# A change to a kernel

A Trainium2 kernel in raw Bass. Each change is traced through the code before it is run; then its result is given, and at the end why.

## The inputs

From the reference program:

~~~python
kernel_name = 'mk_macaron_d1_jaxref_r8_69a2a2'
_drawn_inputs = setup_inputs
def setup_inputs(seed: int=0):
    np.random.seed(seed)
    _w = jnp.asarray
    def _L0_attn_setup():
        import jax, jax.numpy as jnp
        import numpy as np
        COSINE_SIM_SCALE = 8.0
        LN_EPS = 1e-05
        HEADS = 8
        def _l2norm(t, eps=1e-12):
            return t * jax.lax.rsqrt(jnp.sum(t * t, axis=-1, keepdims=True) + eps)
        key = jax.random.key(seed)
        k1, k2, k3 = jax.random.split(key, 3)
        b, n, dim = (2, 256, 128)
        inner = 64
        return {'x': jax.random.normal(k1, (b, n, dim), dtype=jnp.float32), 'ln_w': jnp.ones((dim,), dtype=jnp.float32), 'ln_b': jnp.zeros((dim,), dtype=jnp.float32), 'w_qkv': jax.random.normal(k2, (dim, 3 * inner), dtype=jnp.float32) * 0.02, 'w_out': jax.random.normal(k3, (inner, dim), dtype=jnp.float32) * 0.02}
    _L0_attn_in = _L0_attn_setup()
    def _L0_ffn_setup():
        import jax, jax.numpy as jnp
        import numpy as np
        TEMPERATURE = 0.5
        CAPACITY_FACTOR = 1.25
        TOP_K = 1
        key = jax.random.key(seed)
        ks = jax.random.split(key, 5)
        B, S, D, H, E = (4, 256, 128, 256, 8)
        s = 0.02
        return {'x': jax.random.normal(ks[0], (B, S, D), jnp.float32), 'gate_w': jax.random.normal(ks[1], (E, D), jnp.float32) * s, 'gate_b': jnp.zeros((E,), jnp.float32), 'rms_w': jnp.ones((E,), jnp.float32), 'w1': jax.random.normal(ks[2], (E, D, H), jnp.float32) * s, 'b1': jnp.zeros((E, H), jnp.float32), 'w2': jax.random.normal(ks[3], (E, H, D), jnp.float32) * s, 'b2': jnp.zeros((E, D), jnp.float32)}
    _L0_ffn_in = _L0_ffn_setup()
    _d = {'L0_attn_x': _L0_attn_in['x'], 'L0_attn_ln_w': _L0_attn_in['ln_w'], 'L0_attn_ln_b': _L0_attn_in['ln_b'], 'L0_attn_w_qkv': _L0_attn_in['w_qkv'], 'L0_attn_w_out': _L0_attn_in['w_out'], 'L0_ffn_gate_w': _L0_ffn_in['gate_w'], 'L0_ffn_gate_b': _L0_ffn_in['gate_b'], 'L0_ffn_rms_w': _L0_ffn_in['rms_w'], 'L0_ffn_w1': _L0_ffn_in['w1'], 'L0_ffn_b1': _L0_ffn_in['b1'], 'L0_ffn_w2': _L0_ffn_in['w2'], 'L0_ffn_b2': _L0_ffn_in['b2']}
    _x0 = _d['L0_attn_x']
    _d['L0_attn_x'] = jax.random.normal(jax.random.fold_in(jax.random.key(seed), 1), (2, 1024, 128), dtype=_x0.dtype)
    del _x0
    return _d
def setup_inputs(seed=0):
    import zlib
    import numpy as np
    out = dict(_drawn_inputs(seed))
    spreads = {'L0_attn_ln_w': (1.0, 0.6),
     'L0_attn_ln_b': (0.0, 0.8),
     'L0_ffn_gate_b': (0.0, 0.8),
     'L0_ffn_rms_w': (1.0, 0.6),
     'L0_ffn_b1': (0.0, 0.1),
     'L0_ffn_b2': (0.0, 0.1)}
    factors = {'L0_attn_w_qkv': 4.813, 'L0_attn_w_out': 4.617, 'L0_ffn_gate_w': 8.0}
    for name, (base, spread) in spreads.items():
        noise = np.random.default_rng([zlib.crc32(name.encode()), seed]).standard_normal(out[name].shape)
        drawn = base * np.exp(spread * noise) if base else spread * noise
        out[name] = jnp.asarray(drawn.astype(out[name].dtype))
    for name, factor in factors.items():
        out[name] = (out[name] * factor).astype(out[name].dtype)
    return out
~~~

## The kernel

This version passes the check below. Parts that the changes do not touch are left out, as marked.

~~~python
from contextlib import ExitStack
import concourse.bass as bass
import numpy as np
from concourse import mybir
from concourse.alu_op_type import AluOpType as ALU
P = 128
BATCH, SEQ, DIM = 2, 1024, 128
TOKENS = BATCH * SEQ
TILES = TOKENS // P
GROUP_TILES = 4
GROUP = GROUP_TILES * P
GROUPS = TOKENS // GROUP
EXPERTS, HIDDEN = 8, 256
CHUNKS = EXPERTS * HIDDEN // P
# ... lines 15 to 18 left out
RING = 4
VECTOR_ROUNDS = ((1, 2, 5, 7, 11, 13, 15), (1, 3, 6, 7, 12, 13, 15))
HEADS, HEAD_DIM = 8, 8
INNER = HEADS * HEAD_DIM
QUADS = 2
ROW = 32
# ... lines 25 to 28 left out
S_SETS = 3
# ... lines 30 to 32 left out
Q_GROUPS = SEQ // GROUP
# ... lines 34 to 42 left out
BANK_H, BANK_Y, BANK_LN, BANK_YT, BANK_GATE = 0, 4, 5, 5, 7
# ... lines 44 to 48 left out
def score_items(q_group):
    full = [[(kt, 0, GROUP, 0)] for kt in range(GROUP_TILES * q_group)]
# ... lines 51 to 53 left out
def build(nc, x, ln_w, ln_b, w_qkv, w_out, gate_w, gate_b, rms_w, w1, b1, w2, b2, out):
    f32, f32r, f16 = mybir.dt.float32, mybir.dt.float32r, mybir.dt.float16
# ... lines 56 to 61 left out
    with ctx:
        def sb(name, shape, dt=f32):
            return ctx.enter_context(nc.sbuf_tensor(name, shape, dt))
        def sem(name):
            return ctx.enter_context(nc.semaphore(name))
        x_sb = sb("x_sb", [P, TILES, DIM])
        xT_hi = sb("xT_hi", [P, TOKENS], f32r)
        xT_lo = sb("xT_lo", [P, TOKENS], f32r)
        xf = sb("xf", [P, 2, GROUP])
        w_raw = sb("w_raw", [P, 2 * CHUNKS * P])
        w1_raw, w2_raw = w_raw[:, 0:CHUNKS * P], w_raw[:, CHUNKS * P:2 * CHUNKS * P]
# ... lines 73 to 76 left out
        h = sb("h", [P, RING, GROUP])
        h_hi = sb("h_hi", [P, RING, GROUP], f32r)
        h_lo = sb("h_lo", [P, RING, GROUP], f32r)
        yT = sb("yT", [P, GROUP])
# ... lines 81 to 88 left out
        ident16 = sb("ident16", [P, P], f16)
# ... lines 90 to 98 left out
        logits = sb("logits", [P, GROUP_TILES, EXPERTS])
        gate_tmp = sb("gate_tmp", [P, GROUP_TILES, EXPERTS])
        gate_ms = sb("gate_ms", [P, GROUP_TILES])
        gate_rms = sb("gate_rms", [P, GROUP_TILES])
        gate_max = sb("gate_max", [P, GROUP_TILES])
        gate_tanh = sb("gate_tanh", [P, GROUP_TILES, EXPERTS])
        gate_sum = sb("gate_sum", [P, GROUP_TILES])
        gate_half = sb("gate_half", [P, GROUP_TILES])
        sq = sb("sq", [P, GROUP_TILES, 2 * INNER])
        ss = sb("ss", [P, GROUP_TILES, 2 * HEADS])
        seed = sb("seed", [P, GROUP_TILES, 2 * HEADS], mybir.dt.int32)
        rnorm = sb("rnorm", [P, GROUP_TILES, 2 * HEADS])
        newton = sb("newton", [P, GROUP_TILES, 2 * HEADS])
        qk_raw = sb("qk_raw", [P, GROUP_TILES, 2 * INNER])
        qkn = sb("qkn", [P, 2, GROUP_TILES * HEADS, HEAD_DIM])
# ... lines 114 to 121 stand in the diff
        rden = sb("rden", [P, GROUP_TILES, 4])
        o_tok = sb("o_tok", [P, GROUP_TILES, INNER])
        o_feat = sb("o_feat", [INNER, GROUP])
        ps = ctx.enter_context(nc.psum_tensor("ps", [P, 8, GROUP], f32))
        x_in = [sem(f"x_in{g}") for g in range(GROUPS)]
        small_in, b2_in, rows_in, wqkv_in, wout_in = (sem(n) for n in ("small_in", "b2_in", "rows_in", "wqkv_in", "wout_in"))
        w1_in = [sem(f"w1_in{k}") for k in range(WEIGHT_PARTS)]
        w2_in = [sem(f"w2_in{k}") for k in range(WEIGHT_PARTS)]
        out_stored = sem("out_stored")
        const_self, const_ready = sem("const_self"), sem("const_ready")
        small_t, cols_ready = sem("small_t"), sem("cols_ready")
        w1_hi_ready, w1_ready = sem("w1_hi_ready"), sem("w1_ready")
        w2_hi_ready, w2_ready = sem("w2_hi_ready"), sem("w2_ready")
        bn_done, mv_done, var_done, rstd_done, xn_done, ln_t, xf_done = (
            [sem(f"{n}_{kind}") for kind in ("ffn", "att")]
            for n in ("bn_done", "mv_done", "var_done", "rstd_done", "xn_done", "ln_t", "xf_done"))
        hi_done, xT_ready = sem("hi_done"), sem("xT_ready")
        gate_mm, gate_logits_done, gate_self, gate_rms_done, gate_shifted, gate_tanh_done, gate_ready = (
            sem(n) for n in ("gate_mm", "gate_logits_done", "gate_self", "gate_rms_done", "gate_shifted", "gate_tanh_done",
                             "gate_ready"))
        up_done, gelu_done, h_hi_done, split_done, down_done = (
            sem(n) for n in ("up_done", "gelu_done", "h_hi_done", "split_done", "down_done"))
        y_evac, y_t, resid = sem("y_evac"), sem("y_t"), sem("resid")
# ... lines 145 to 152 stand in the diff
        steps = []
        for u, (b, qg, quad) in enumerate(units):
            items = score_items(qg)
            for k, item in enumerate(items):
                for pair in range(2):
                    steps.append(dict(unit=u, b=b, qg=qg, quad=quad, pair=pair, item=item, first=(k == 0),
                                      last=(k == len(items) - 1), local=k,
                                      diagonal=any(kt >= GROUP_TILES * qg for kt, *_ in item)))
        masks_until, n_masks = [], 0
        for st in steps:
            n_masks += len(st["item"]) if st["diagonal"] else 0
            masks_until.append(n_masks)
        quad_steps = len(steps) // 2
        quads_until_unit = [max(i for i, st in enumerate(steps) if st["unit"] == u) // 2 + 1 for u in range(len(units))]
# ... lines 167 to 170 left out
        jobs = [(u0 + 1, "rows", 0), (u0 + 2, "q_stack", LAST - 1), (u0 + 3, "k_stack", LAST - 1),
                (u1 + 1, "rows", 1), (u1 + 2, "features", 1), (u1 + 3, "project", 1),
                (u1 + 4, "ln", LAST), (u1 + 5, "qk", LAST), (u1 + 6, "v", LAST), (u2 + 4, "rows", 2),
                (u2 + 5, "q_stack", LAST), (u2 + 6, "k_stack", LAST)]
        for u in range(3, len(units) - 1):
            at = last_quad[u] + 1
            jobs.append((at, "rows", u))
# ... lines 178 to 182 left out
        jobs += [(quad_steps, "rows", u), (quad_steps, "features", u), (quad_steps, "project", u)]
        assert len({at for at, *_ in jobs}) == len(jobs) - 2
        job_number = {(kind, arg): n for n, (_, kind, arg) in enumerate(jobs)}
# ... lines 186 to 192 left out
        def rounded_until(layer, F, c):
            first, second = (len(chunks) for chunks in VECTOR_ROUNDS)
            here = sum(i <= c for i in VECTOR_ROUNDS[layer])
            return first * F + here if layer == 0 else second * F + (first - second) * GROUPS + here
        def ffn_groups(eng, layer, group):
            group(0)
            if layer == 0:
                for g in range(1, GROUPS - 1):
                    group(g)
            else:
                with eng.Fori(1, GROUPS - 1) as g:
                    group(g)
            group(GROUPS - 1)
        def schedule(layer, first, last):
# ... lines 207 to 212 stand in the diff
                done = NEWTON_OPS * p + 4 * step
                if done:
                    eng.wait_ge(newton_done, done)
                eng.tensor_tensor(newton[:, :, :], rnorm[:, :, :], rnorm[:, :, :], ALU.mult).then_inc(newton_done, 1)
                eng.wait_ge(newton_done, done + 1)
                eng.tensor_tensor(newton[:, :, :], newton[:, :, :], ss[:, :, :], ALU.mult).then_inc(newton_done, 1)
                eng.wait_ge(newton_done, done + 2)
                eng.tensor_scalar(newton[:, :, :], newton[:, :, :], -0.5, 1.5, ALU.mult, ALU.add).then_inc(newton_done, 1)
                eng.wait_ge(newton_done, done + 3)
                eng.tensor_tensor(rnorm[:, :, :], rnorm[:, :, :], newton[:, :, :], ALU.mult).then_inc(newton_done, 1)
        def low_features(eng, g):
            part = ds(g * GROUP, GROUP)
            eng.tensor_tensor(xT_lo[:, part], xf[:, FFN, :], xT_hi[:, part].bitcast(f32), ALU.subtract).then_inc(xT_ready, 1)
        def unit_vectors(eng, p):
            if p < LAST:
                eng.wait_ge(qkv_copied, p + 1)
            else:
                eng.wait_ge(job_emptied, job_number["qk", p] + 1)
# ... lines 231 to 233 left out
            for which in range(2):
                eng.tensor_tensor(
# ... lines 236 to 238 left out
                    .to_broadcast([P, GROUP_TILES, HEADS, HEAD_DIM]), ALU.mult).then_inc(qkn_done, 1)
        def high_parts():
            return ((q_stack[:, :, 0:2 * HEAD_DIM].rearrange("p h (a d) -> p h a d", a=2), 0),
                    (k_stack[:, :, :].rearrange("p h (a b d) -> p h a b d", a=2, b=2)[:, :, :, 0, :], 1))
        def twice(which):
            return qkn[:, which, :, :].unsqueeze(2).to_broadcast([P, GROUP_TILES * HEADS, 2, HEAD_DIM])
        def low_parts(eng, p):
            eng.wait_ge(hi16_done, 2 * p + 2)
            for stack, which, at in ((q_stack, 0, 2 * HEAD_DIM), (k_stack, 1, HEAD_DIM)):
                eng.tensor_tensor(stack[:, :, at:at + HEAD_DIM], qkn[:, which, :, :], stack[:, :, 0:HEAD_DIM],
# ... lines 249 to 251 left out
        def _(sp):
            w1_v = w1.rearrange("e d h -> d e h")
            w2_v = w2.rearrange("e (c p) d -> p (e c) d", p=P)
            sp.dma_start(x_sb[:, 0:4, :], x_d[:, 0:4, :]).then_inc(x_in[0], 16)
            def load_w1(k):
                sp.dma_start(w1_raw[:, PART * k:PART * k + PART].rearrange("d (e h) -> d e h", e=2),
                             w1_v[:, 2 * k:2 * k + 2, :]).then_inc(w1_in[k], 16)
            def load_w2(k):
                sp.dma_start(w2_raw[:, PART * k:PART * k + PART].rearrange("p (c d) -> p c d", c=4),
                             w2_v[:, 4 * k:4 * k + 4, :]).then_inc(w2_in[k], 16)
            load_w1(0)
            sp.dma_start(small[0:CHUNKS, :], b1.rearrange("e (c p) -> (e c) p", p=P)).then_inc(small_in, 16)
            sp.dma_start(small[CHUNKS:CHUNKS + 1, :], ln_w.unsqueeze(0)).then_inc(small_in, 16)
            sp.dma_start(small[CHUNKS + 1:CHUNKS + 2, :], ln_b.unsqueeze(0)).then_inc(small_in, 16)
            sp.dma_start(small[CHUNKS + 2:SMALL, :], gate_w).then_inc(small_in, 16)
            sp.dma_start(b2_sb[:, :], b2).then_inc(b2_in, 16)
            load_w2(0)
            load_w1(1)
            load_w2(1)
            load_w1(2)
            sp.dma_start(gate_b_row[:, :], gate_b.partition_broadcast(P)).then_inc(rows_in, 16)
            sp.dma_start(rms_w_row[:, :], rms_w.partition_broadcast(P)).then_inc(rows_in, 16)
            load_w2(2)
            load_w1(3)
            load_w2(3)
            for g in range(1, GROUPS):
# ... lines 278 to 294 stand in the diff
                    sp.wait_ge(resid, GROUP_TILES * GROUPS + t1)
                    sp.dma_start(out_d[:, t0:t1, :], x_sb[:, t0:t1, :]).then_inc(out_stored, 16)
            sp.wait_ge(out_stored, 16 * (GROUPS + 1))
        @block.tensor
        def _(pe):
            def ln_transpose(kind, n, others):
                at_start = isinstance(n, int) and n == 0 and kind == FFN
                if not at_start:
                    pe.wait_ge(xn_done[kind], GROUP_TILES * n + GROUP_TILES)
                pe.wait_ge(xf_done[kind], n)
                pe.wait_ge(xf_done[1 - kind], others)
                for i in range(GROUP_TILES):
                    if at_start:
                        pe.wait_ge(xn_done[kind], i + 1)
                    m = pe.transpose(ps[:, BANK_LN, P * i:P * i + P], xn[:, kind, i, :], ident[:, :])
                m.then_inc(ln_t[kind], 1)
            def gate_product(F):
                pe.wait_ge(xf_done[FFN], F + 1)
                pe.wait_ge(gate_logits_done, F)
                for i in range(GROUP_TILES):
                    m = pe.matmul(ps[:, BANK_GATE, EXPERTS * i:EXPERTS * i + EXPERTS], xf[:, FFN, P * i:P * i + P],
                                  cols[:, COL_GATE:COL_GATE + EXPERTS], start=True, stop=True)
                m.then_inc(gate_mm, 1)
            def up(F, c, g):
# ... lines 319 to 321 left out
                bank = ps[:, BANK_H + c % RING, :]
                w = slice(P * c, P * c + P)
                cols_g = ds(g * GROUP, GROUP)
                pe.matmul(bank, w1_hi[:, w], xT_hi[:, cols_g], start=True, stop=False)
                pe.matmul(bank, w1_hi[:, w], xT_lo[:, cols_g], start=False, stop=False)
                pe.matmul(bank, w1_lo[:, w], xT_hi[:, cols_g], start=False, stop=True).then_inc(up_done, 1)
            def down(F, c):
                pe.wait_ge(split_done, CHUNKS * F + c + 1)
                if isinstance(F, int) and F == 0 and c % 4 == 0:
                    pe.wait_ge(w2_ready, c // 4 + 1)
                w = slice(P * c, P * c + P)
                y = ps[:, BANK_Y, :]
# ... lines 334 to 336 left out
            def y_transposes(F, bank=BANK_YT, ln_groups=GROUPS, att_groups=LAST):
                pe.wait_ge(y_evac, F + 1)
                if bank == BANK_LN:
# ... lines 340 to 344 left out
                for i in range(GROUP_TILES):
                    m = pe.transpose(ps[:, bank, P * i:P * i + P], yT[:, P * i:P * i + P], ident[:, :])
                m.then_inc(y_t, 1)
            def ffn_group(layer, g):
# ... lines 349 to 353 left out
                for c in range(CHUNKS):
                    if c:
                        down(F, c)
                    if c + LAG < CHUNKS:
                        if layer == 0 and g == 0 and (c + LAG) % 4 == 0:
                            pe.wait_ge(w1_ready, (c + LAG) // 4 + 1)
# ... lines 360 to 365 left out
                        if layer or not first:
                            pe.wait_ge(y_evac, F)
                        down(F, 0)
                        if not first:
                            y_transposes(F - 1, ln_groups=F + 1, att_groups=g - 1 if operands else LAST)
                    if layer == 1 and first and c in (2, 4, 6):
                        fill(len(jobs) - 4 + c // 2)
                    if c == at["gate_product"]:
                        if operands and g >= 3:
                            pe.wait_ge(kT_done, g - 2)
                        if operands and g >= 2:
                            pe.wait_ge(qkv_copied, g - 1)
                        if layer == 1 and first:
                            pe.wait_ge(job_emptied, len(jobs))
# ... lines 380 to 386 stand in the diff
                        if layer or not first:
                            pe.wait_ge(resid, GROUP_TILES * F)
                        ln_transpose(FFN, F + 1, max(g - 1, 0) if layer == 0 else LAST)
                    if operands and g >= 2 and c == at["qk_transpose"]:
                        stack_transposes(g - 2)
                    if operands and g >= 1 and c == at["att_transpose"]:
                        pe.wait_ge(resid, GROUP_TILES * F)
                        ln_transpose(ATT, g - 1, min(g + 2, GROUPS))
                    if operands and g >= 1 and c == at["att_qkv"]:
                        qkv_products(g - 1)
            def qkv_products(p):
                if p == 0:
                    pe.wait_ge(wqkv_in, 16)
                pe.wait_ge(xf_done[ATT], p + 1)
                if p == LAST - 1:
                    pe.wait_ge(qT_done, p)
                else:
                    pe.wait_ge(gate_logits_done, p + 2)
                    pe.wait_ge(qT_done, p)
                    pe.wait_ge(kT_done, p)
                for i in range(GROUP_TILES):
                    m = pe.matmul(ps[:, qkv_banks(p)[i // 2], 192 * (i % 2):192 * (i % 2) + 192], xf[:, ATT, P * i:P * i + P],
                                  wqkv_sb[:, :], start=True, stop=True)
                m.then_inc(qkv_mm, 1)
            def transpose_stack(stack, bank):
                dst = ps[:, bank, :].bitcast(f16)
                for quad in range(QUADS):
                    for i in range(GROUP_TILES):
                        src = stack[:, HEADS * i + 4 * quad:HEADS * i + 4 * quad + 4, :].rearrange("p h r -> p (h r)")
                        m = pe.transpose(dst[:, GROUP * quad + P * i:GROUP * quad + P * i + P], src, ident16[:, :])
                return m
            def stack_transposes(p):
                pe.wait_ge(stack_done, 2 * p + 2)
                pe.wait_ge(qkv_copied, p + 1)
                pe.wait_ge(gate_logits_done, p + 3)
                pe.wait_ge(qT_done, p)
                pe.wait_ge(kT_done, p)
                transpose_stack(q_stack, BANK_QT)
                transpose_stack(k_stack, BANK_KT).then_inc(stack_t, 1)
            def scores(s):
# ... lines 427 to 440 stand in the diff
                st = steps[s]
                bank = output_bank(st["unit"])
                if st["first"] and st["unit"] == 0:
                    pe.wait_ge(kT_done, LAST - 1)
                if st["first"] and st["unit"] == 1:
                    pe.wait_ge(resid, GROUP_TILES * GROUPS)
                if st["first"] and st["unit"] > 1:
                    pe.wait_ge(job_emptied, sum(at < k for at, *_ in jobs))
                if st["diagonal"]:
                    pe.wait_ge(mask_done, masks_until[s + 1])
                else:
                    pe.wait_ge(exp_done, s + 2)
                for n, (kt, q0, width, at) in enumerate(st["item"]):
                    for j in range(4):
                        m = pe.matmul(ps[ROW * j:ROW * j + ROW, bank, q0:q0 + width],
                                      v_ones[:, SEQ // P * st["b"] + kt, 4 * st["quad"] + j, :],
                                      probs[:, (s + j // 2) % P_SLOTS, j % 2, at:at + width],
                                      start=(st["first"] and n == 0), stop=(st["last"] and n == len(st["item"]) - 1))
                m.then_inc(pv_done, 1)
            def fill(n):
                _, kind, arg = jobs[n]
                bank = ps[:, job_bank(n), :]
                if n:
                    pe.wait_ge(job_emptied, n)
                tiles = [slice(P * i, P * i + P) for i in range(GROUP_TILES)]
                if kind in ("q_stack", "k_stack"):
                    pe.wait_ge(stack_done, 2 * arg + 2)
                    m = transpose_stack(q_stack if kind == "q_stack" else k_stack, job_bank(n))
                elif kind in ("ln", "ffn_ln"):
                    norm = ATT if kind == "ln" else FFN
                    pe.wait_ge(xn_done[norm], GROUP_TILES * (LAST + 1 if kind == "ln" else GROUPS + 1))
                    for i, tile in enumerate(tiles):
                        m = pe.transpose(bank[:, tile], xn[:, norm, i, :], ident[:, :])
                elif kind == "qk":
                    for tile in tiles:
                        m = pe.matmul(bank[:, tile], xf[:, ATT, tile], wqkv_sb[:, 0:2 * INNER], start=True, stop=True)
                elif kind == "v":
                    for i, tile in enumerate(tiles):
                        m = pe.matmul(bank[:, INNER * i:INNER * i + INNER], xf[:, ATT, tile],
                                      wqkv_sb[:, 2 * INNER:3 * INNER], start=True, stop=True)
                elif kind == "rows":
                    pe.wait_ge(o_copied, arg + 1)
                    for tile in tiles:
                        m = pe.transpose(bank[:, tile], oT[:, tile], ident[:, :])
                elif kind == "features":
                    for i, tile in enumerate(tiles):
                        m = pe.transpose(bank[0:INNER, tile], o_tok[:, i, :], ident[:, :])
                elif kind == "project":
                    for tile in tiles:
                        m = pe.matmul(bank[:, tile], o_feat[:, tile], wout_sb[:, :], start=True, stop=True)
                m.then_inc(job_filled, 1)
            pe.wait_ge(const_self, 1)
            for _ in range(WARM_UP):
                pe.matmul(ps[:, BANK_H + RING - 1, 0:P], ones[:, :], ones[:, :], start=True, stop=True)
            pe.wait_ge(const_ready, 1)
            pe.wait_ge(small_in, 64)
            pe.transpose(ps[:, BANK_GATE, 0:SMALL], small[:, :], ident[0:SMALL, 0:SMALL])
            pe.wait_ge(b2_in, 16)
            pe.matmul(ps[:, BANK_GATE, COL_B2:COL_B2 + 1], b2_sb[:, :], ones[0:EXPERTS, 0:1],
                      start=True, stop=True).then_inc(small_t, 1)
            ln_transpose(FFN, 0, 0)
            pe.wait_ge(xT_ready, 1)
            pe.wait_ge(w1_ready, 1)
            for c in range(LAG):
                up(0, c, 0)
            ffn_groups(nc.tensor, 0, lambda g: ffn_group(0, g))
            pe.wait_ge(qT_done, 2)
            pe.wait_ge(wout_in, 16)
            next_job = 0
            for k in range(quad_steps + PV_LAG):
                if k < quad_steps:
# ... lines 512 to 520 stand in the diff
                        if s < S_SETS:
                            if s == 1:
                                pe.wait_ge(gelu_done, CHUNKS * GROUPS)
                            else:
                                pe.wait_ge(qkv_copied, LAST)
                                pe.wait_ge(y_evac, GROUPS)
                                pe.wait_ge(xf_done[FFN], GROUPS)
                        scores(s)
                    if k == 0:
                        y_transposes(LAST, BANK_YT_LAST)
                if k >= PV_LAG:
                    if k == quad_steps + PV_LAG - 1:
                        pe.wait_ge(xT_ready, GROUPS + 1)
                        for c in range(LAG):
                            pe.wait_ge(exp_done, len(steps) - 2 + c // 2 + 1)
# ... lines 536 to 541 left out
            for half, bank in enumerate((BANK_YT, BANK_YT_LAST)):
# ... lines 543 to 545 left out
                for i in halves[half]:
                    m = pe.transpose(ps[:, bank, P * i:P * i + P], yT[:, P * i:P * i + P], ident[:, :])
                m.then_inc(y_t, 1)
        @block.scalar
        def _(act):
            def ffn_features(layer, F, g):
# ... lines 552 to 554 left out
                nc.scalar.activation(xf[:, FFN, :], ps[:, BANK_LN, :], ACT.Copy).then_inc(xf_done[FFN], 1)
                act.wait_ge(xf_done[FFN], F + 1)
                nc.scalar.activation(xT_hi[:, ds(g * GROUP, GROUP)], xf[:, FFN, :], ACT.Copy).then_inc(hi_done, 1)
            def affine_features(p):
                act.wait_ge(ln_t[ATT], p + 1)
                act.wait_ge(qkv_mm, p)
                nc.scalar.activation(xf[:, ATT, :], ps[:, BANK_LN, :], ACT.Identity, bias=cols[:, COL_LNB:COL_LNB + 1],
                                     scale=cols[:, COL_LNW:COL_LNW + 1]).then_inc(xf_done[ATT], 1)
            def qkv_halves(p):
                return [(half, ps[:, qkv_banks(p)[half], 0:384].rearrange("p (t c) -> p t c", t=2)) for half in range(2)]
            def square_qk(p):
                act.wait_ge(qkv_mm, p + 1)
                act.wait_ge(seed_done, SEED_OPS * p)
                for half, qkv in qkv_halves(p):
                    nc.scalar.activation(sq[:, 2 * half:2 * half + 2, :], qkv[:, :, 0:2 * INNER], ACT.Square).then_inc(sq_done, 1)
            def copy_qkv(p):
                act.wait_ge(qkn_done, 2 * p)
# ... lines 572 to 578 stand in the diff
                                                ACT.Copy)
# ... lines 580 to 589 stand in the diff
                act.wait_ge(qkn_done, 2 * p + 2)
                if p:
                    act.wait_ge(stack_t, p)
                for dst, which in high_parts():
                    nc.scalar.activation(dst, twice(which), ACT.Copy).then_inc(hi16_done, 1)
            def gate_tanh_of(F):
                act.wait_ge(gate_shifted, F + 1)
                nc.scalar.activation(gate_tanh[:, :, :], gate_tmp[:, :, :], ACT.Tanh, scale=-1.0).then_inc(gate_tanh_done, 1)
            def gelu(layer, F, c):
                n = CHUNKS * F + c
                act.wait_ge(up_done, n + 1)
                slot = c % RING
                bias = cols[:, COL_B1 + c:COL_B1 + c + 1]
                if not (isinstance(n, int) and n < RING):
                    act.wait_ge(split_done, n - RING + 1)
                    act.wait_ge(down_done, n - RING + 1)
                first = nc.scalar.activation(h[:, slot, :], ps[:, BANK_H + slot, :], ACT.Gelu, bias=bias)
                if not vector_rounds(layer, c):
                    nc.scalar.activation(h_hi[:, slot, :], ps[:, BANK_H + slot, :], ACT.Gelu, bias=bias).then_inc(gelu_done, 1)
                else:
                    first.then_inc(gelu_done, 1)
            def exp_scores(s):
# ... lines 612 to 614 left out
                width = sum(w for _, _, w, _ in steps[s]["item"])
                bank = 2 * (s % S_SETS)
                nc.scalar.activation(probs[:, s % P_SLOTS, :, 0:width], ps[:, bank:bank + 2, 0:width], ACT.Exp,
                                     scale=SCALE).then_inc(exp_done, 1)
            def evacuate_y(F):
# ... lines 620 to 623 left out
                width = GROUP // 2 if at_end else GROUP
                for q0 in range(0, GROUP, width):
                    nc.scalar.activation(yT[:, q0:q0 + width], ps[:, BANK_Y, q0:q0 + width], ACT.Identity,
# ... lines 627 to 663 left out
            def weight_hi(k):
                part = slice(PART * k, PART * k + PART)
                act.wait_ge(w2_in[k], 16)
                nc.scalar.activation(w2_hi[:, part], w2_raw[:, part], ACT.Copy).then_inc(w2_hi_ready, 1)
            act.wait_ge(const_self, 3)
# ... lines 669 to 671 left out
            nc.scalar.activation(xT_hi[:, 0:GROUP], ps[:, BANK_LN, :], ACT.Copy).then_inc(hi_done, 1)
            act.wait_ge(xT_ready, 1)
            nc.scalar.activation(xf[:, FFN, :], ps[:, BANK_LN, :], ACT.Copy).then_inc(xf_done[FFN], 1)
# ... lines 675 to 685 left out
        def _(dve):
# ... lines 687 to 707 left out
            def gate_logits(F):
                dve.wait_ge(gate_mm, F + 1)
                dve.tensor_tensor(logits[:, :, :], ps[:, BANK_GATE, 0:GROUP_TILES * EXPERTS].rearrange("p (t e) -> p t e", e=EXPERTS),
# ... lines 711 to 748 left out
            def residual(F, g, tiles=range(GROUP_TILES), bank=BANK_YT, transposed=1):
                dve.wait_ge(y_t, F + transposed)
                dve.wait_ge(gate_ready, 5 * F + 5)
                for i in tiles:
                    xi = x_tile(g, i)
                    dve.scalar_tensor_tensor(xi, ps[:, bank, P * i:P * i + P], gate_half[:, i:i + 1], xi,
                                             ALU.mult, ALU.add).then_inc(resid, 1)
            def square_sums(p):
# ... lines 757 to 759 left out
                dve.tensor_reduce(ss[:, :, :].rearrange("p t h -> p (t h)"),
                                  sq[:, :, :].rearrange("p t (h d) -> p (t h) d", d=HEAD_DIM), AX.X, ALU.add).then_inc(seed_done, 1)
# ... lines 762 to 773 left out
            def own_squares(p):
                dve.wait_ge(job_emptied, job_number["qk", p] + 1)
                dve.tensor_tensor(sq[:, :, :], qk_raw[:, :, :], qk_raw[:, :, :], ALU.mult).then_inc(sq_done, 2)
            def stacks(p):
                dve.wait_ge(qkn_done, 2 * p + 2)
                if p == LAST:
                    dve.wait_ge(job_filled, job_number["k_stack", p - 1] + 1)
# ... lines 781 to 785 left out
            def copy_q(p):
                dve.wait_ge(stack_t, p + 1)
                dve.tensor_copy(qT[:, :, GROUP * p:GROUP * p + GROUP],
                                ps[:, BANK_QT, :].bitcast(f16).rearrange("p (a q) -> p a q", a=QUADS)).then_inc(qT_done, 1)
            def ffn_group(layer, g):
# ... lines 791 to 795 left out
                for c in range(CHUNKS):
# ... lines 797 to 839 left out
                    if layer == 1 and first:
# ... lines 841 to 844 left out
                        if c == 7:
                            dve.wait_ge(job_emptied, len(jobs))
# ... lines 847 to 858 left out
            def weight_parts(k):
                part = slice(PART * k, PART * k + PART)
                dve.wait_ge(w1_in[k], 16)
                dve.tensor_copy(w1_hi[:, part], w1_raw[:, part]).then_inc(w1_hi_ready, 1)
                dve.wait_ge(w1_hi_ready, k + 1)
                dve.tensor_tensor(w1_lo[:, part], w1_raw[:, part], w1_hi[:, part].bitcast(f32),
                                  ALU.subtract).then_inc(w1_ready, 1)
            def copy_o(u):
                dve.wait_ge(pv_done, quads_until_unit[u])
                if u:
                    dve.wait_ge(job_filled, job_number["rows", u - 1] + 1)
                dve.tensor_copy(oT[:, :], ps[:, output_bank(u), :]).then_inc(o_copied, 1)
            def empty(n):
                _, kind, arg = jobs[n]
                bank = ps[:, job_bank(n), :]
                dve.wait_ge(job_filled, n + 1)
                if kind == "q_stack":
# ... lines 876 to 884 stand in the diff
                                      ALU.mult, ALU.add).then_inc(job_emptied, 1)
                elif kind == "qk":
                    dve.wait_ge(qkn_done, 2 * arg)
                    dve.tensor_copy(qk_raw[:, :, :].rearrange("p t c -> p (t c)"), bank).then_inc(job_emptied, 1)
                elif kind == "v":
                    dve.tensor_copy(v_ones[:, 4 * arg:4 * arg + 4, :, 0:HEAD_DIM],
                                    bank[:, 0:GROUP_TILES * INNER].rearrange("p (t h d) -> p t h d", t=GROUP_TILES, h=HEADS)
                                    ).then_inc(job_emptied, 1)
                elif kind == "ffn_ln":
                    dve.wait_ge(gate_mm, GROUPS)
                    dve.tensor_copy(xf[:, FFN, :], bank).then_inc(xf_done[FFN], 1)
                    dve.wait_ge(xf_done[FFN], GROUPS + 1)
                    dve.tensor_copy(xT_hi[:, 0:GROUP], bank).then_inc(job_emptied, 1)
                elif kind == "rows":
                    quad = units[arg][2]
                    rows = bank.rearrange("p (t h r) -> p t h r", t=GROUP_TILES, h=4)
                    dve.reciprocal(rden[:, :, :], rows[:, :, :, HEAD_DIM]).then_inc(rden_done, 1)
                    dve.wait_ge(rden_done, arg + 1)
                    dve.tensor_tensor(o_tok[:, :, 4 * HEAD_DIM * quad:4 * HEAD_DIM * (quad + 1)].rearrange("p t (h d) -> p t h d", h=4),
                                      rows[:, :, :, 0:HEAD_DIM],
                                      rden[:, :, :].unsqueeze(3).to_broadcast([P, GROUP_TILES, 4, HEAD_DIM]),
                                      ALU.mult).then_inc(job_emptied, 1)
                elif kind == "features":
                    dve.tensor_copy(o_feat[:, :], bank[0:INNER, :]).then_inc(job_emptied, 1)
                elif kind == "project":
# ... lines 910 to 915 stand in the diff
            normalise(FFN, 0, 0)
            dve.wait_ge(small_t, 1)
            dve.tensor_copy(cols[:, :], ps[:, BANK_GATE, 0:SMALL + 1]).then_inc(cols_ready, 1)
            dve.wait_ge(hi_done, 1)
            dve.tensor_tensor(xT_lo[:, 0:GROUP], ps[:, BANK_LN, :], xT_hi[:, 0:GROUP].bitcast(f32),
                              ALU.subtract).then_inc(xT_ready, 1)
            weight_parts(1)
            weight_parts(2)
            for c in range(LAG):
                split(0, 0, c)
            ffn_groups(nc.vector, 0, lambda g: ffn_group(0, g))
            residual(LAST, LAST, bank=BANK_YT_LAST)
            dve.wait_ge(resid, GROUP_TILES * GROUPS)
            stats(ATT, LAST, range(GROUP_TILES))
# ... lines 930 to 934 left out
            for n, (_, kind, arg) in enumerate(jobs[:-3]):
                if kind == "ffn_ln":
                    normalise(FFN, GROUPS, 0)
                if kind == "rows":
                    copy_o(arg)
                empty(n)
                if (kind, arg) == ("rows", 0):
# ... lines 942 to 949 left out
                if (kind, arg) == ("project", 1):
                    dve.wait_ge(job_emptied, n + 1)
                    first_stats(GROUPS)
                if kind == "ffn_ln":
                    dve.wait_ge(job_emptied, n + 1)
                    low_features(dve, 0)
            dve.wait_ge(job_emptied, len(jobs) - 3)
# ... lines 957 to 962 left out
        def _(pool):
# ... lines 964 to 990 left out
                    inverse_lengths(pool, g - 2)
                gate_root(F)
                if layer == 0 and g >= 2:
                    unit_vectors(pool, g - 2)
                if layer == 0 and g >= 1:
                    ln_twice(g - 1)
                if layer == 0 and g >= 2:
                    low_parts(pool, g - 2)
                if not last:
                    pool.wait_ge(hi_done, F + 2 - layer)
                    low_features(pool, g + 1)
            pool.memset(ones[:, :], 1.0).then_inc(const_self, 1)
            pool.memset(neg_half[:, :], -0.5).then_inc(const_self, 1)
            pool.memset(ln_eps[:, :], LN_EPS).then_inc(const_self, 1)
# ... lines 1005 to 1010 stand in the diff
                pool.wait_ge(w2_hi_ready, k + 1)
                pool.tensor_tensor(w2_lo[:, part], w2_raw[:, part], w2_hi[:, part].bitcast(f32),
                                   ALU.subtract).then_inc(w2_ready, 1)
# ... lines 1014 to 1031 stand in the diff
                pool.wait_ge(exp_done, s + 1)
                for _, _, _, at in st["item"]:
                    region = probs[:, s % P_SLOTS, :, at:at + P]
                    pool.affine_select(region, region, [[0, 2], [1, P]], ALU.is_ge, 0.0, base=0,
                                       channel_multiplier=-1).then_inc(mask_done, 1)
                if s == 3:
                    ln_twice(LAST)
                if s == 2 * last_quad[3] + 1:
                    ln_once(GROUPS)
            ffn_groups(nc.gpsimd, 1, lambda g: ffn_group(1, g))
_INPUTS = ["L0_attn_x", "L0_attn_ln_w", "L0_attn_ln_b", "L0_attn_w_qkv", "L0_attn_w_out", "L0_ffn_gate_w", "L0_ffn_gate_b",
           "L0_ffn_rms_w", "L0_ffn_w1", "L0_ffn_b1", "L0_ffn_w2", "L0_ffn_b2"]
def kernel(**inputs):
    import concourse.bacc as bacc
    from concourse.bass_utils import run_bass_kernel_spmd
# ... lines 1047 to 1052 left out
    out = nc.dram_tensor("out_x", (BATCH, SEQ, DIM), mybir.dt.float32, kind="ExternalOutput").ap()
    build(nc, *args, out)
    return run_bass_kernel_spmd(nc, [arrays], core_ids=[0]).results[0]["out_x"]
~~~

## The check

Each version is built for the chip and then run in the instruction-level simulator with its race detector on. The run must end, and the outputs must be finite and agree with the reference within bounds. A version can fail by a data race, a semaphore race, a deadlock, NaN or inf, wrong values, a read of memory that it has not written, or a refusal by the build. The simulator fills memory that was never written with NaN and refuses most reads of bytes that still belong to an earlier tile.

## Change 1, to the kernel above

~~~diff
--- before.py
+++ after.py
@@ -114,8 +114,7 @@
         q_stack = sb("q_stack", [P, GROUP_TILES * HEADS, ROW], f16)
         k_stack = sb("k_stack", [P, GROUP_TILES * HEADS, ROW], f16)
         qT = sb("qT", [P, QUADS, TOKENS], f16)
-        kT = sb("kT", [P, QUADS, GROUP], f16)
-        kT_wide = [w_raw[:, :].bitcast(f16).rearrange("p (j t) -> p j t", j=4), sb("kT_wide1", [P, 4, TOKENS], f16)]
+        kT = sb("kT", [P, QUADS, TOKENS], f16)
         v_ones = sb("v_ones", [P, TILES, HEADS, ROW])
         probs = sb("probs", [P, P_SLOTS, 2, GROUP])
         oT = sb("oT", [P, GROUP])
@@ -145,8 +144,8 @@
         qkv_mm, qkv_copied, sq_done, seed_done, newton_done, qkn_done, hi16_done, stack_done, stack_t, qT_done, kT_done = (
             sem(n) for n in ("qkv_mm", "qkv_copied", "sq_done", "seed_done", "newton_done", "qkn_done", "hi16_done",
                              "stack_done", "stack_t", "qT_done", "kT_done"))
-        k_spread = [[sem(f"k_spread{p}_{quad}") for quad in range(QUADS)] for p in range(GROUPS)]
         scores_done, exp_done, mask_done, pv_done = (sem(n) for n in ("scores_done", "exp_done", "mask_done", "pv_done"))
+        v_zero = sem("v_zero")
         o_copied, rden_done = sem("o_copied"), sem("rden_done")
         job_filled, job_emptied = sem("job_filled"), sem("job_emptied")
         units = [(b, qg, quad) for b in range(BATCH) for qg in range(Q_GROUPS) for quad in range(QUADS)]
@@ -207,6 +206,8 @@
             return AT_LAST if layer == 0 and last else AT_FIRST if layer == 1 and first else AT
         def qkv_banks(p):
             return (BANK_LN, BANK_QT) if p == LAST - 1 else (BANK_QT, BANK_KT)
+        def stack_words(stack):
+            return stack[:, :, :].rearrange("p h r -> p (h r)").bitcast(f32)
         def inverse_lengths(eng, p):
             eng.wait_ge(seed_done, SEED_OPS * p + SEED_OPS)
             for step in range(3):
@@ -278,17 +279,6 @@
                 sp.dma_start(x_sb[:, 4 * g:4 * g + 4, :], x_d[:, 4 * g:4 * g + 4, :]).then_inc(x_in[g], 16)
             sp.dma_start(wqkv_sb[:, :], w_qkv).then_inc(wqkv_in, 16)
             sp.dma_start(wout_sb[:, :], w_out).then_inc(wout_in, 16)
-            for p in range(GROUPS):
-                sp.wait_ge(const_ready, 4)
-                if p < GROUPS // 2:
-                    sp.wait_ge(kT_done, p + 1)
-                else:
-                    sp.wait_ge(job_emptied, job_number["k_stack", p] + 1)
-                for quad in range(QUADS):
-                    for j in range(4):
-                        rows = slice(ROW * j, ROW * j + ROW)
-                        sp.dma_start(kT_wide[quad][rows, j, GROUP * p:GROUP * p + GROUP],
-                                     kT[rows, quad, :]).then_inc(k_spread[p][quad], 16)
             for g in range(GROUPS):
                 for tiles in (halves if g == LAST else (range(GROUP_TILES),)):
                     t0, t1 = 4 * g + tiles[0], 4 * g + tiles[-1] + 1
@@ -380,7 +370,7 @@
                         gate_product(F)
                     if operands and last and c == at["first_scores"]:
                         pe.wait_ge(qT_done, 1)
-                        pe.wait_ge(k_spread[0][0], 64)
+                        pe.wait_ge(kT_done, 1)
                         pe.wait_ge(gelu_done, CHUNKS * GROUPS - 2)
                         scores(0)
                     if c == at["ln_transpose"] and not last:
@@ -427,14 +417,14 @@
                 st = steps[s]
                 if s >= S_SETS:
                     pe.wait_ge(exp_done, s - S_SETS + 1)
-                for hd in range(2):
-                    j = 2 * st["pair"] + hd
-                    bank = 2 * (s % S_SETS) + hd
-                    for kt, q0, width, at in st["item"]:
-                        k0 = SEQ * st["b"] + P * kt
-                        qc = SEQ * st["b"] + GROUP * st["qg"] + q0
-                        m = pe.matmul(ps[:, bank, at:at + width], kT_wide[st["quad"]][:, j, k0:k0 + P],
-                                      qT[:, st["quad"], qc:qc + width], start=True, stop=True)
+                for kt, q0, width, at in st["item"]:
+                    k0 = SEQ * st["b"] + P * kt
+                    qc = SEQ * st["b"] + GROUP * st["qg"] + q0
+                    for hd in range(2):
+                        j = 2 * st["pair"] + hd
+                        rows = slice(ROW * j, ROW * j + ROW)
+                        m = pe.matmul(ps[:, 2 * (s % S_SETS) + hd, at:at + width], kT[rows, st["quad"], k0:k0 + P],
+                                      qT[rows, st["quad"], qc:qc + width], start=True, stop=True)
                 m.then_inc(scores_done, 1)
             def pv(k):
                 s = 2 * k
@@ -512,9 +502,10 @@
                     st = steps[2 * k]
                     if st["first"]:
                         p = Q_GROUPS * st["b"] + st["qg"]
-                        pe.wait_ge(k_spread[p][st["quad"]], 64)
-                        if st["b"]:
-                            pe.wait_ge(job_emptied, job_number["q_stack", p] + 1)
+                        if p < GROUPS // 2:
+                            pe.wait_ge(kT_done, p + 1)
+                        else:
+                            pe.wait_ge(job_emptied, job_number["k_stack", p] + 1)
                     for s in (2 * k, 2 * k + 1):
                         if s == 0:
                             continue
@@ -572,7 +563,8 @@
                 for half, qkv in qkv_halves(p):
                     nc.scalar.activation(qk_raw[:, 2 * half:2 * half + 2, :], qkv[:, :, 0:2 * INNER], ACT.Copy)
                 if p == 0:
-                    act.wait_ge(const_ready, 3)
+                    act.wait_ge(const_self, 7)
+                    act.wait_ge(v_zero, 1)
                 for half, qkv in qkv_halves(p):
                     last = nc.scalar.activation(v_ones[:, 4 * p + 2 * half:4 * p + 2 * half + 2, :, 0:HEAD_DIM],
                                                 qkv[:, :, 2 * INNER:3 * INNER].rearrange("p t (h d) -> p t h d", h=HEADS),
@@ -580,10 +572,7 @@
                 last.then_inc(qkv_copied, 1)
             def copy_k(p):
                 act.wait_ge(stack_t, p + 1)
-                if p:
-                    for spread in k_spread[p - 1]:
-                        act.wait_ge(spread, 64)
-                nc.scalar.activation(kT[:, :, :],
+                nc.scalar.activation(kT[:, :, GROUP * p:GROUP * p + GROUP],
                                      ps[:, BANK_KT, :].bitcast(f16).rearrange("p (a q) -> p a q", a=QUADS),
                                      ACT.Copy).then_inc(kT_done, 1)
             def high_stacks(p):
@@ -876,9 +865,7 @@
                     dve.tensor_copy(qT[:, :, GROUP * arg:GROUP * arg + GROUP],
                                     bank.bitcast(f16).rearrange("p (a q) -> p a q", a=QUADS)).then_inc(job_emptied, 1)
                 elif kind == "k_stack":
-                    for spread in k_spread[arg - 1]:
-                        dve.wait_ge(spread, 64)
-                    dve.tensor_copy(kT[:, :, :], bank.bitcast(f16).rearrange("p (a q) -> p a q", a=QUADS)).then_inc(job_emptied, 1)
+                    dve.tensor_copy(kT[:, :, GROUP * arg:GROUP * arg + GROUP], bank.bitcast(f16).rearrange("p (a q) -> p a q", a=QUADS)).then_inc(job_emptied, 1)
                 elif kind == "ln":
                     dve.wait_ge(qkv_mm, LAST)
                     dve.tensor_scalar(xf[:, ATT, :], bank, cols[:, COL_LNW:COL_LNW + 1], cols[:, COL_LNB:COL_LNB + 1],
@@ -910,6 +897,7 @@
                     t0 = SEQ // P * units[arg][0] + GROUP_TILES * units[arg][1]
                     xi = x_sb[:, t0:t0 + GROUP_TILES, :].rearrange("p t d -> p (t d)")
                     dve.tensor_tensor(xi, bank, xi, ALU.add).then_inc(job_emptied, 1)
+            dve.memset(v_ones[:, 0:TILES // 2, :, HEAD_DIM + 1:ROW].rearrange("p t h r -> p (t h) r"), 0.0).then_inc(v_zero, 1)
             dve.wait_ge(x_in[0], 16)
             first_stats(0)
             weight_parts(0)
@@ -1005,6 +993,10 @@
             pool.wait_ge(const_self, 3)
             pool.affine_select(ident[:, :], ones[:, :], [[1, P]], ALU.is_equal, 0.0, base=0,
                                channel_multiplier=-1).then_inc(const_ready, 1)
+            pool.memset(stack_words(q_stack), 0.0).then_inc(const_self, 1)
+            pool.memset(stack_words(k_stack), 0.0).then_inc(const_self, 1)
+            pool.memset(v_ones[:, :, :, HEAD_DIM:HEAD_DIM + 1].rearrange("p t h r -> p (t h) r"), 1.0).then_inc(const_self, 1)
+            pool.memset(v_ones[:, TILES // 2:TILES, :, HEAD_DIM + 1:ROW].rearrange("p t h r -> p (t h) r"), 0.0).then_inc(const_self, 1)
             ln_once(0)
             for k in range(4):
                 part = slice(PART * k, PART * k + PART)
@@ -1014,18 +1006,8 @@
             ffn_group(0, 0)
             pool.wait_ge(const_ready, 1)
             pool.tensor_copy(ident16[:, :], ident[:, :]).then_inc(const_ready, 1)
-            pool.memset(v_ones[:, :, :, :].rearrange("p t h r -> p (t h r)"), 0.0).then_inc(const_self, 1)
-            pool.memset(q_stack[:, :, :].rearrange("p h r -> p (h r)"), 0.0).then_inc(const_self, 1)
-            pool.memset(k_stack[:, :, :].rearrange("p h r -> p (h r)"), 0.0).then_inc(const_self, 1)
-            pool.wait_ge(w1_ready, 4)
-            pool.wait_ge(w2_ready, 4)
-            pool.memset(w_raw[:, :], 0.0).then_inc(const_self, 1)
-            pool.wait_ge(const_self, 7)
-            pool.memset(v_ones[:, :, :, HEAD_DIM:HEAD_DIM + 1].rearrange("p t h r -> p (t h) r"), 1.0).then_inc(const_ready, 1)
             for g in range(1, GROUPS):
                 ffn_group(0, g)
-                if g == 1:
-                    pool.memset(kT_wide[1].rearrange("p j t -> p (j t)"), 0.0).then_inc(const_ready, 1)
             for s, st in enumerate(steps):
                 if not st["diagonal"]:
                     continue
~~~

### Trace

1. The hunks, in order.
- Buffers: `kT` grows from [P, 2, 512] to [P, 2, 2048] f16, and both `kT_wide` buffers go.
- Semaphores: `k_spread` goes, `v_zero` is new.
- `stack_words`: an f32 view of an f16 stack.
- SP: the spreading DMAs and their waits go.
- PE `first_scores`: waits `kT_done` 1.
- PE `scores`: operands of 32 rows, loop order item then `hd`.
- PE unit start: waits `kT_done` or `job_emptied`.
- ACT `copy_qkv`: waits `const_self` 7 and `v_zero` 1.
- ACT `copy_k` and DVE `k_stack`: write slice p of `kT`.
- DVE start: memset of `v_ones` tiles 0-7, columns 9-31.
- Pool start: four memsets (`q_stack`, `k_stack`, `v_ones` column 8, tiles 8-15 columns 9-31).
- Pool later: the old memsets and their waits go.

2. Space. `kT` grows from 2 KiB to 8 KiB per partition, and `kT_wide1` releases 4*2048*2 = 16 KiB. The sum falls.

3. Is the sum over 32 rows the same product? Before, `kT_wide[quad][:, j, ...]` held head j in rows 32j..32j+31 and zeros elsewhere, against all 128 rows of `qT`. Now `kT[rows, quad, k0:k0+P]` meets `qT[rows, ...]`, whose nonzero terms are exactly those. The stacks hold q as (hi, hi, lo, 0) and k as (hi, lo, hi, 0), 8 wide each, so the product is hi*hi + hi*lo + lo*hi. Columns 24:32 must be zero in both; step 8 checks this.

4. Are the operands legal? Both start at partition 32j, j = 0..3, with K = 32, M = 128 and width up to 512. The Trainium skill's page on TensorE allows row tiles starting at 0/32/64/96 when both operands start there. Output starts at partition 0 and stays within one 512-word bank.

5. Can two row tiles write one PSUM bank at once? The PSUM page calls that a collision even between TensorE writes. For s = 0 (pair 0): `hd` 0 uses row tile 0 into bank 0, `hd` 1 uses row tile 1 into bank 1. A diagonal step with several items repeats the same row tile in the same bank at other `at` columns. s = 1 uses tiles 2, 3 in banks 2, 3; s = 2 uses tiles 0, 1 in banks 4, 5. s = 3 puts tile 2 into bank 0, but first `pe.wait_ge(exp_done, 1)`, which follows the matmuls of s = 0. The same holds for a middle step and the last: s - 3 has been read out first. `pv` uses an output bank and full-row operands. No bank sees two row tiles unordered.

6. What precedes s = 0 in banks 0 and 1? Chunks 12 and 13 of the last group used them, and `gelu_done >= CHUNKS * GROUPS - 2` covers both. s = 1 waits for all gelus. s = 2 keeps its waits on `qkv_copied`, `y_evac` and `xf_done`. Each score matmul has start and stop, so clearing the bits harms no open sum.

7. Are the `kT` bytes written before each read? Units give p = 2*b + qg.
- p = 0: `kT_done >= 1`, both in `first_scores` and at the unit start; `qT_done >= 1` stands beside the former.
- p = 1: `kT_done >= 2` covers tokens 0-1023; `qT_done >= 2` stands before the loop.
- p = 2: `job_emptied >= job_number["k_stack", 2] + 1`. Job `q_stack` 2 has the earlier number, so the counter covers the q copy too.
- p = 3: the job of `k_stack` 3 is later still, so keys of p = 2 and 3 are both in.
The slices are disjoint, so the dropped `k_spread` waits, which guarded reuse of one 512-column buffer, leave no overwrite unguarded. A cycle? The old wait already needed the same `kT_done` or `job_emptied` through SP, so the new waits ask for less.

8. Stacks. The view has 32*32 f16 = 1024 elements, so 512 f32 words, an even whole. Pool zeroes both at its start. ACT writes the high parts only after `copy_qkv(0)` passed `const_self >= 7`; Pool's `low_parts` waits `hi16_done`. Memset, high part, low part are thus ordered, and 24:32 stays zero. DVE's later `stacks` follow `qkn_done` of later groups.

9. `const_self` count. Three memsets, then Pool itself waits for 3, then `affine_select`, then four more: total 7. Could ACT's `const_self >= 3` be met by a different increment? Increments 4-7 are issued only after the first three have landed. The wait for 7 needs every one.

10. `v_ones` coverage. Columns 0-7: ACT for tiles 0-11, DVE job `v` for 12-15. Column 8: Pool, all tiles. Columns 9-31: DVE for tiles 0-7, Pool for 8-15. Nothing is left NaN. The t and h dims merge, since t steps 256 words = 8*32. Two engines write at the same time in tiles 0-7, Pool at column 8 and DVE at 9-31, but no byte is shared. PE reads after `qkv_copied`, which follows ACT's waits for both memset sets. DVE's memset is its first instruction, so `v_zero` cannot stall.

11. `ident16`. `const_ready` now ends at 2, and ACT's old wait for 3 had also ordered this copy. Does the PE still see it? `stack_transposes` waits `stack_done >= 2 * p + 2`. The low parts of group 0 are issued by Pool in `ffn_group(0, 2)`, after the `ident16` copy. Their increment line is left out. The GPSIMD page says each core finishes its share of N before starting N+1, and completion needs all eight; a later Pool completion therefore implies the earlier one. The PE's wait for `const_self` 1 on `ones` rests on the same order. If the stack's increment came from ACT instead, this chain would be weaker, but `low_parts` is the last writer, and `unit_vectors` on Pool gives `qkn_done`, which ACT waits for, also after `ident16`. Either way the copy comes first.

12. Removed waits. Pool's `w1_ready` 4 and `w2_ready` 4 guarded zeroing `w_raw`, which is no longer overwritten. SP's `const_ready` 4, `kT_done` and `job_emptied` guarded only the spreads; output stores keep `resid`. No printed wait now needs `const_ready` above 2; lines left out cannot be checked for one, nor for a leftover `k_spread`.

13. Weighing. No fault follows from the printed lines. The riskiest new accesses are the row-tiled score matmuls, closed by one row tile per bank and `exp_done, s - S_SETS + 1`; next comes `ident16`, closed by Pool's order into `qkn_done` and `stack_done`. The forecast is that the version passes, with a small remainder for the interleaved `v_ones` memsets and the unseen lines.

Verdict before the run: it passes the check (chance of passing: 85 in 100).

### Result

The version passed the check. It also gave the right result on a Trainium2 chip.

## Why change 1 passed

A near version deadlocked:

~~~text
DeadlockException: Deadlock detected!
simulate(): machine quiescent with 8 timeline(s) still parked — deadlock:
  The program has branches, so an instruction said to be still to come may never run.
  Core 0: ACT is stuck at I-2215 (Activation, kernel.py:568): const_ready (Sem119) is 2 and must be >= 3. Everything found on this core that adds to it has run; PL I-4255 (TensorCopy, kernel.py:1007) is the last in program order.
  Core 0: PL is stuck at I-4271 (TensorTensor, kernel.py:954): mv_done_ffn (Sem128) is 12 and must be >= 16. DVE I-3267 (BNStatsAggregate, kernel.py:685) would add 1, but comes 6 instructions after I-3258, where DVE is stuck; 15 more instructions would add to it.
[cut]
~~~

From that version to this one:

~~~diff
--- before.py
+++ after.py
@@ -564,5 +564,6 @@
                     nc.scalar.activation(qk_raw[:, 2 * half:2 * half + 2, :], qkv[:, :, 0:2 * INNER], ACT.Copy)
                 if p == 0:
-                    act.wait_ge(const_ready, 3)
+                    act.wait_ge(const_self, 7)
+                    act.wait_ge(v_zero, 1)
                 for half, qkv in qkv_halves(p):
                     last = nc.scalar.activation(v_ones[:, 4 * p + 2 * half:4 * p + 2 * half + 2, :, 0:HEAD_DIM],
~~~

The easiest place to break was the handshake before ACT writes V into `v_ones`. The old kernel waited `act.wait_ge(const_ready, 3)`, and the third increment came from Pool's column-8 memset, which then ran after the full zeroing.

The change moves that memset to Pool's start and makes it increment `const_self`. It also deletes the `kT_wide[1]` memset, which gave the fourth increment. Only `affine_select` and the `ident16` copy still add to `const_ready`, so it ends at 2.

The near version kept the wait for 3. Its message says `const_ready` "is 2 and must be >= 3" and names the TensorCopy PL I-4255 as the last adder, which is likely the `ident16` copy. ACT parks at I-2215. PL's wait on `mv_done_ffn` is likely downstream of it.

The passing lines are `act.wait_ge(const_self, 7)` and `act.wait_ge(v_zero, 1)`. Seven is three early memsets plus four new ones, and `v_zero` covers DVE's half. The rule is from the code: a wait must not exceed the increments that remain.

The row-tiled scores hold too. The PSUM page forbids different row tiles in one bank at the same time. Each `hd` has its own bank, and `exp_done, s - S_SETS + 1` precedes the bank's reuse.

The trace in hindsight. The forecast was right. Steps 9 and 11 decided it: step 9 counts 3 + 4 = 7 increments of `const_self`, and step 11 has `const_ready` ending at 2, exactly the value in the near version's message. Step 10 adds the `v_zero` half. 

Step 11 rested partly on the left-out increment of `stack_done` and on an inference about Pool completion order. Step 12 left open whether an unseen line still used `k_spread` or needed `const_ready` above 2. The finished run settles step 12: a leftover `k_spread` would be an undefined name, and a wait above 2 that had to pass would deadlock. For step 11 it shows only that the race detector found no race; it does not prove the inference about completion order. The simulator found no race among the split `v_ones` memsets, and the chip run gave the right result with the row-tiled scores.

To carry over. When a change moves or deletes instructions that increment a semaphore, recount the increments left and compare them with every remaining wait. Check too that each replaced wait covers all the new writers, on every engine.
